# A change to a kernel

A Trainium2 kernel in Tile. Each change is traced through the code before it is run; then its result is given, and at the end why.

## The inputs

The reference program's inputs, by name, type and shape:

~~~text
L0_attn_x: float32 [8, 512, 256]
L0_attn_norm1_w: float32 [256]
L0_attn_norm2_w: float32 [256]
L0_attn_in_proj_w: float32 [1280, 256]
L0_attn_out_proj_w: float32 [256, 256]
L0_attn_fc_w: float32 [1024, 256]
L0_attn_proj_w: float32 [256, 1024]
L0_ffn_gate_w: float32 [8, 256]
L0_ffn_gate_b: float32 [8]
L0_ffn_w1: float32 [8, 256, 1024]
L0_ffn_b1: float32 [8, 1024]
L0_ffn_w3: float32 [8, 256, 1024]
L0_ffn_b3: float32 [8, 1024]
L0_ffn_w2: float32 [8, 512, 256]
L0_ffn_b2: float32 [8, 256]
L0_ffn_sw1: float32 [256, 1024]
L0_ffn_sb1: float32 [1024]
L0_ffn_sw3: float32 [256, 1024]
L0_ffn_sb3: float32 [1024]
L0_ffn_sw2: float32 [512, 256]
L0_ffn_sb2: float32 [256]
L1_attn_Wq: float32 [256, 1024]
L1_attn_Wk: float32 [256, 1024]
L1_attn_Wv: float32 [256, 512]
L1_attn_Wa: float32 [256, 8]
L1_attn_Wb: float32 [256, 8]
L1_attn_Wg: float32 [256, 512]
L1_attn_Wo: float32 [512, 256]
L1_attn_A_log: float32 [8]
L1_attn_dt_bias: float32 [8]
L1_attn_conv_q: float32 [1024, 4]
L1_attn_conv_k: float32 [1024, 4]
L1_attn_conv_v: float32 [512, 4]
L1_attn_o_norm_w: float32 [64]
L1_ffn_Wg: float32 [256, 1]
L1_ffn_Wq: float32 [256, 256]
L1_ffn_Wk: float32 [256, 256]
L1_ffn_Wv: float32 [256, 256]
L1_ffn_Wo: float32 [256, 256]
~~~

## The kernel

This version passes the check below. Parts that the changes do not touch are left out, as marked.

~~~python
import math
from contextlib import ExitStack
import numpy as np
import concourse.bacc as bacc
import concourse.bass as bass
import concourse.tile as tile
from concourse import mybir
from concourse.bass_utils import run_bass_kernel_spmd
from concourse._compat import with_exitstack
from concourse.masks import make_identity
F32 = mybir.dt.float32
R32 = mybir.dt.float32r
# ... lines 13 to 17 left out
PSUM = bass.MemoryType.PSUM
DRAM = bass.MemoryType.DRAM
P = 128
B, T, D = 8, 512, 256
NT = T // P
# ... lines 23 to 26 left out
SLOTS = 256
C1 = T // 2
H2, HD = 16, 16
H1, VD = 8, 64
CAP = B * T + SLOTS
TILES = (2 * B * T - E) // SLOTS + E
WCOLS = 2 * DK * I2 + I2 // 2 // P * D
def bc(ap, axis, n):
    ap = ap.unsqueeze(axis)
    shape = list(ap.shape)
    shape[axis] = n
    return ap.to_broadcast(shape)
class Pair:
    def __init__(self, pool, shape, name, **kw):
        tag = kw.pop("tag", name)
        self.hi = pool.tile(shape, R32, name=f"{name}_hi", tag=f"{tag}_hi", **kw)
        self.lo = pool.tile(shape, R32, name=f"{name}_lo", tag=f"{tag}_lo", **kw)
    def __getitem__(self, key):
        p = object.__new__(Pair)
        p.hi, p.lo = self.hi[key], self.lo[key]
        return p
@with_exitstack
def block(ctx: ExitStack, tc: tile.TileContext, a: dict, out: bass.AP, parts="ABCD"):
    nc = tc.nc
    V, S, G, TE = nc.vector, nc.scalar, nc.gpsimd, nc.tensor
# ... lines 52 to 54 left out
    ident = cst([P, P], "ident")
# ... lines 56 to 65 left out
        G.affine_select(out=ap, in_=ap, pattern=pattern, compare_op=op, fill=fill, base=base, channel_multiplier=cm)
# ... lines 67 to 82 left out
    def seq(ap):
        return ap.rearrange("(t p) d -> p t d", p=P)
    def rows(ap):
        return ap.rearrange("(c p) f -> p c f", p=P)
    dram = ctx.enter_context(tc.tile_pool(name="dram", bufs=1, space=DRAM))
# ... lines 88 to 90 left out
    slots = dram.tile([E * CAP, D], F32, name="slots")
    ye = dram.tile([TILES * SLOTS, D], F32, name="ye")
    def first_block():
        with ExitStack() as cx:
            wp = cx.enter_context(tc.tile_pool(name="a_w", bufs=1))
# ... lines 96 to 101 left out
            with tc.tile_pool(name="a_raw", bufs=3) as rp:
# ... lines 103 to 122 left out
            first = [wp.tile([P, T], F32, name=f"first{n}") for n in range(2)]
            for f in first:
                G.memset(f, 0.0)
            sm = cx.enter_context(tc.tile_pool(name="a_sm", bufs=3))
            tk = cx.enter_context(tc.tile_pool(name="a_tk", bufs=2))
            ch = cx.enter_context(tc.tile_pool(name="a_ch", bufs=2))
            big = cx.enter_context(tc.tile_pool(name="a_big", bufs=1))
            pm = cx.enter_context(tc.tile_pool(name="a_pm", bufs=6, space=PSUM))
# ... lines 131 to 134 left out
                    pt = pm.tile([P, T], F32, name=f"pt{n}_{c}", tag="pm")
# ... lines 136 to 140 left out
            X, Z, H, Y = {}, {}, {}, {}
# ... lines 142 to 156 left out
            def mix(b):
                hT = turn(H.pop(b), f"a{b}")
                Y[b] = y = Pair(ch, [P, DK, T], f"y{b}", tag="y")
                for c in range(DK):
                    def project(which):
                        ps = pm.tile([P, T], F32, name=f"pp{b}_{c}_{which}", tag="pm")
# ... lines 163 to 171 left out
                    dec = chan("a")
# ... lines 173 to 182 left out
                    ms = pm.tile([P, T], F32, name=f"ms{b}_{c}", tag="pm")
# ... lines 184 to 202 left out
            def join(b):
                z, y = Z[b], Y.pop(b)
                for t in range(NT):
                    ps = po.tile([P, D], F32, name=f"po{b}_{t}", tag="po")
                    products(ps, [(y[:, k, t * P : (t + 1) * P], wout[:, k]) for k in range(DK)])
                    V.scalar_tensor_tensor(z[:, t, :], ps, RES, z[:, t, :], ALU.mult, ALU.add)
                h = tk.tile([P, NT, D], F32, name=f"h2{b}", tag="h")
                ss = sm.tile([P, NT], F32, name=f"ss{b}", tag="ss")
                for t in range(NT):
                    S.activation(h[:, t, :], z[:, t, :], AF.Square, accum_out=ss[:, t : t + 1])
                S.activation(ss, ss, AF.Sqrt, bias=eps6, scale=1.0 / D)
                V.reciprocal(ss, ss)
                for t in range(NT):
                    V.tensor_scalar(h[:, t, :], z[:, t, :], ss[:, t : t + 1], None, ALU.mult)
                G.tensor_add(X[b], X[b], z)
                H[b] = h
# ... lines 219 to 223 left out
                    ps = pm.tile([P, T], F32, name=f"pf{b}_{f}", tag="pm")
# ... lines 225 to 246 left out
    slot = [cst([P, B, NT], f"slot{n}") for n in range(2)]
# ... lines 248 to 251 left out
    G.iota(first_slot, [[CAP, E]], base=0, channel_multiplier=0, allow_small_or_imprecise_dtypes=True)
# ... lines 253 to 268 left out
    def route(b, x, sm, tk, pm):
# ... lines 270 to 282 left out
            pt = pm.tile([P, T], F32, name=f"pbz{b}_{c}", tag="pm")
# ... lines 284 to 286 left out
        pl = pm.tile([P, P], F32, name=f"pl{b}", tag="pm")
# ... lines 288 to 292 left out
        pl = pm.tile([P, NT, 32], F32, name=f"plt{b}", tag="pm")
# ... lines 294 to 322 left out
        ps = pm.tile([P, NT + 1, E], F32, name=f"psl{b}", tag="pm")
        TE.matmul(ps, below, own, start=True, stop=False)
        TE.matmul(ps, ones, past, start=False, stop=True)
        old, new = free[b % 2], free[(b + 1) % 2]
# ... lines 327 to 335 left out
    def place(sm):
# ... lines 337 to 340 left out
        G.iota(pad, [[P, 2], [0, E]], base=0, channel_multiplier=1, allow_small_or_imprecise_dtypes=True)
# ... lines 342 to 350 left out
        step = sm.tile([P, E, n], F32, name="step", tag="step")
        G.iota(step, [[0, E], [SLOTS, n]], base=0, channel_multiplier=0, allow_small_or_imprecise_dtypes=True)
# ... lines 353 to 360 left out
        add = sm.tile([P, B * NT], F32, name="add", tag="add")
# ... lines 362 to 371 left out
        G.iota(num, [[1, TILES], [0, E]], base=0, channel_multiplier=0, allow_small_or_imprecise_dtypes=True)
        done = sm.tile([1, TILES, E], F32, name="done", tag="done")
# ... lines 374 to 387 left out
    def experts(row, table):
        with ExitStack() as cx:
            wp = cx.enter_context(tc.tile_pool(name="b_w", bufs=1))
            ring = cx.enter_context(tc.tile_pool(name="b_ring", bufs=2))
# ... lines 392 to 465 left out
            for kind, n in units():
# ... lines 467 to 469 left out
                else:
                    e = nc.sync.value_load(table[0:1, 0, n : n + 1], min_val=0, max_val=E - 1)
                    at = nc.sync.value_load(table[0:1, 1, n : n + 1], min_val=0, max_val=E * CAP - SLOTS)
# ... lines 473 to 481 left out
    def combine(b, row, tk):
# ... lines 483 to 489 left out
        for t in range(NT):
            for n in range(2):
# ... lines 492 to 494 left out
                V.scalar_tensor_tensor(x[:, t, :], g, weight[n][:, b, t : t + 1], x[:, t, :], ALU.mult, ALU.add)
        return x
    kTs = [dram.tile([P, H1, T], F32, name=f"kT{b}") for b in range(B)]
    qTs = [dram.tile([P, H1, T], F32, name=f"qT{b}") for b in range(B)]
    vTs = [dram.tile([P, H1 // 2, T], F32, name=f"vT{b}") for b in range(B)]
    gates = [dram.tile([NT, P, H1 * VD], F32, name=f"gates{b}") for b in range(B)]
    alphas = [dram.tile([NT, H1, P], F32, name=f"alphas{b}") for b in range(B)]
    x2 = [dram.tile([T, D], F32, name=f"x2_{b}") for b in range(B)]
    x3 = [dram.tile([T, D], F32, name=f"x3_{b}") for b in range(B)]
    dec = [cst([P, 3, NT, H1], f"dec{b}") for b in range(B)]
    qn = [cst([P, NT, H1], f"qn{b}") for b in range(B)]
    kn = [cst([P, NT, H1], f"kn{b}") for b in range(B)]
    bk = [cst([P, NT, H1], f"bk{b}") for b in range(B)]
    kd = [cst([P, NT, H1], f"kd{b}") for b in range(B)]
# ... lines 509 to 514 left out
    def projections(row):
        with ExitStack() as cx:
            wp = cx.enter_context(tc.tile_pool(name="c_w", bufs=1))
            wq = Pair(wp, [P, DK, H1 * P], "wq")
            wk = Pair(wp, [P, DK, H1 * P], "wk")
            wv = Pair(wp, [P, DK, H1 * VD], "wv")
            wg = Pair(wp, [P, DK, H1 * VD], "wg")
            wab = Pair(wp, [P, DK, 32], "wab")
            with tc.tile_pool(name="c_raw", bufs=2) as rp:
                for dst, n in ((wk, "gWk"), (wv, "gWv"), (wq, "gWq"), (wg, "gWg"), (wab, "gWab")):
                    for c in range(DK):
                        raw = rp.tile([P, dst.hi.shape[-1]], F32, name=f"raw{n}{c}", tag="raw")
                        nc.sync.dma_start(raw, a[n][c * P : (c + 1) * P, :])
                        S.copy(dst.hi[:, c], raw)
                        V.tensor_sub(dst.lo[:, c], raw, f32(dst.hi[:, c]))
            conv = wp.tile([P, 20, 4], F32, name="conv")
            nc.scalar.dma_start(conv, a["gconv"])
            dtb = wp.tile([P, H1], F32, name="dtb")
            nc.scalar.dma_start(dtb, a["gdt_bias"].partition_broadcast(P))
            na = wp.tile([P, H1], F32, name="na")
            nc.scalar.dma_start(na, a["gA_log"].partition_broadcast(P))
            S.activation(na, na, AF.Exp)
            V.tensor_scalar(na, na, -1.0, None, ALU.mult)
            onw = wp.tile([P, VD], F32, name="onw")
            nc.scalar.dma_start(onw, a["go_norm_w"].partition_broadcast(P))
            pick = wp.tile([P, 4, 32], F32, name="pick")
# ... lines 541 to 543 left out
            sm = cx.enter_context(tc.tile_pool(name="c_sm", bufs=2))
            tk = cx.enter_context(tc.tile_pool(name="c_tk", bufs=2))
            ch = cx.enter_context(tc.tile_pool(name="c_ch", bufs=3))
            pm = cx.enter_context(tc.tile_pool(name="c_pm", bufs=6, space=PSUM))
            po = cx.enter_context(tc.tile_pool(name="c_po", bufs=2, space=PSUM))
            def decays(b, xT):
# ... lines 550 to 554 left out
                S.copy(ab, ps)
                pab = po.tile([P, NT, 32], F32, name=f"pabt{b}", tag="po")
                for t in range(NT):
                    TE.transpose(pab[:, t, :], ab[:, t * P : (t + 1) * P], ident[:32, :32])
                beta = s3("beta")
                S.activation(beta, pab[:, :, H1 : 2 * H1], AF.Tanh, scale=0.5)
                V.tensor_scalar(beta, beta, 1.0, None, ALU.add)
                y, e, u, l, d = s3("sp_y"), s3("sp_e"), s3("sp_u"), s3("sp_l"), s3("sp_d")
                V.tensor_add(y, pab[:, :, 0:H1], bc(dtb, 1, NT))
                V.scalar_tensor_tensor(e, y, -1.0, y, ALU.mult, ALU.max)
                S.activation(e, e, AF.Exp, scale=-1.0)
                V.tensor_scalar(u, e, 1.0, None, ALU.add)
                S.activation(l, u, AF.Ln)
                V.tensor_scalar(u, u, -1.0, None, ALU.add)
# ... lines 569 to 574 left out
                V.scalar_tensor_tensor(l, y, 0.0, l, ALU.max, ALU.add)
                g = s3("g")
                V.tensor_mul(g, l, bc(na, 1, NT))
                ps = po.tile([P, 3, NT, H1], F32, name=f"pdec{b}", tag="po")
                for n, m in enumerate((le, gt, ones)):
                    TE.matmul(ps[:, n, :, :], m, g, start=True, stop=True)
                S.activation(dec[b], ps, AF.Exp)
                S.activation(u, g, AF.Exp)
                pt = po.tile([NT * H1, P], F32, name=f"pal{b}", tag="po")
                TE.transpose(pt, u, ident)
                al = sm.tile([NT * H1, P], F32, name=f"al{b}", tag="al")
                V.tensor_copy(al, pt)
                V.memset(al[:, 0:1], 0.0)
                nc.sync.dma_start(alphas[b].rearrange("t h p -> (t h) p"), al)
                return beta
            for b in range(B):
                x = combine(b, row, tk)
                nc.sync.dma_start(seq(x2[b]), x)
# ... lines 593 to 597 left out
                for t in range(NT):
                    V.tensor_scalar(z[:, t, :], x[:, t, :], mv[:, t, 0:1], rs[:, t : t + 1], ALU.subtract, ALU.mult)
                xT = Pair(tk, [P, DK, T], f"cxT{b}", tag="xT")
                for c in range(DK):
                    pt = pm.tile([P, T], F32, name=f"cpt{b}_{c}", tag="pm")
                    for t in range(NT):
                        TE.transpose(pt[:, t * P : (t + 1) * P], z[:, t, c * P : (c + 1) * P], ident)
                    S.copy(xT.hi[:, c], pt)
                    V.tensor_sub(xT.lo[:, c], pt, f32(xT.hi[:, c]))
                beta = decays(b, xT)
                ss = po.tile([P, T], F32, name=f"pss{b}", tag="po")
                def channels(dst, w, m, at, norm):
                    for n in range(m):
                        ps = pm.tile([P, T], F32, name=f"pc{b}_{at}_{n}", tag="pm")
                        products(ps, [(w[:, k, n * P : (n + 1) * P], xT[:, k]) for k in range(DK)])
                        y, y2 = (ch.tile([P, T], F32, name=f"c{v}{b}_{at}_{n}", tag=f"c{v}") for v in ("y", "y2"))
                        tap = [conv[:, at + n, j : j + 1] for j in range(4)]
                        S.activation(y, ps, AF.Copy, scale=tap[3])
                        S.activation(y2[:, 1:], ps[:, : T - 1], AF.Copy, scale=tap[2])
                        V.scalar_tensor_tensor(y[:, 2:], ps[:, : T - 2], tap[1], y[:, 2:], ALU.mult, ALU.add)
                        V.scalar_tensor_tensor(y2[:, 3:], ps[:, : T - 3], tap[0], y2[:, 3:], ALU.mult, ALU.add)
                        G.tensor_add(y[:, 1:], y[:, 1:], y2[:, 1:])
                        o = ch.tile([P, T], F32, name=f"co{b}_{at}_{n}", tag="co", bufs=4)
                        S.activation(o, y, AF.Silu)
                        nc.sync.dma_start(dst[b][:, n, :], o)
                        if norm is not None:
                            sq = ch.tile([P, T], F32, name=f"sq{b}_{at}_{n}", tag="sq", bufs=5)
                            G.tensor_mul(sq, o, o)
                            sqs.append(sq)
                            if n % 4 == 3:
                                j = norm + n // 4
                                for i in range(4):
                                    TE.matmul(ss[32 * i : 32 * i + 32, :], pick[:, j], sqs.pop(0), start=j == 0, stop=j == 3, tile_position=(0, 32 * i))
                sqs = []
                channels(kTs, wk, 8, 8, 0)
                channels(vTs, wv, 4, 16, None)
                channels(qTs, wq, 8, 0, 2)
                for t in range(NT):
                    ps = pm.tile([P, H1, VD], F32, name=f"pg{b}_{t}", tag="pm")
                    products(ps, [(xT[:, k, t * P : (t + 1) * P], wg[:, k]) for k in range(DK)])
                    gate = ch.tile([P, H1, VD], F32, name=f"gate{b}_{t}", tag="gate")
                    S.activation(gate, ps, AF.Silu)
                    G.tensor_mul(gate, gate, bc(onw, 1, H1))
                    nc.sync.dma_start(gates[b][t], gate)
                s_ = ch.tile([P, T], F32, name=f"ssc{b}", tag="ssc", bufs=1)
                S.copy(s_, ss)
                pt = pm.tile([P, NT, 4, 32], F32, name=f"psst{b}", tag="pm")
                for t in range(NT):
                    TE.transpose(pt[:, t], s_[:, t * P : (t + 1) * P], ident)
                n2 = sm.tile([P, NT, 4, 4], F32, name=f"n2_{b}", tag="n2")
                V.tensor_scalar(n2, pt[:, :, :, 0:4].rearrange("p t i j -> p t j i"), 1e-12, None, ALU.max)
                kk = n2[:, :, 0:2].rearrange("p t j i -> p t (j i)")
                qq = n2[:, :, 2:4].rearrange("p t j i -> p t (j i)")
                S.activation(kn[b], kk, AF.Sqrt)
                S.activation(qn[b], qq, AF.Sqrt)
                V.reciprocal(qn[b], qn[b])
                V.reciprocal(bk[b], kk)
                V.tensor_mul(bk[b], bk[b], beta)
                V.tensor_mul(kd[b], bk[b], dec[b][:, 1])
    def recurrence():
        with ExitStack() as cx:
            wp = cx.enter_context(tc.tile_pool(name="r_w", bufs=1))
            wo = Pair(wp, [P, H1 * VD // P, D], "gwo")
            with tc.tile_pool(name="r_raw", bufs=2) as rp:
                raw = rp.tile([P, H1 * VD // P, D], F32, name="rawo")
                nc.sync.dma_start(raw, rows(a["gWo"]))
                S.copy(wo.hi, raw)
                V.tensor_sub(wo.lo, raw, f32(wo.hi))
            blocks = dram.tile([2, NT, H1, 4, 32, 32], F32, name="blocks")
            turned = dram.tile([2, NT, H1, 4, 32, 32], F32, name="turned")
            ups = [wp.tile([P, NT, H1, P], F32, name=f"up{n}") for n in range(2)]
# ... lines 669 to 761 stand in the diff
                for h in range(H1):
# ... lines 763 to 849 stand in the diff
                oq = un.tile([P, H1, VD], F32, name=f"oq{b}_{t}", tag="oq", bufs=1)
                S.activation(oq, o, AF.Square)
                ms = sm.tile([P, H1], F32, name=f"oms{b}_{t}", tag="oms")
                V.tensor_reduce(ms, oq, AX.X, ALU.add)
# ... lines 854 to 862 stand in the diff
                for c in range(H1 // 2):
                    TE.transpose(pt[:, c, :], gate[:, 2 * c : 2 * c + 2, :], ident)
# ... lines 865 to 900 stand in the diff
        with ExitStack() as cx:
            wp = cx.enter_context(tc.tile_pool(name="d_w", bufs=1))
            wq, wk, wv, wo = (Pair(wp, [P, DK, D], f"m{n}") for n in ("wq", "wk", "wv", "wo"))
            with tc.tile_pool(name="d_raw", bufs=2) as rp:
                for dst, n in ((wq, "mWq"), (wk, "mWk"), (wv, "mWv"), (wo, "mWo")):
                    raw = rp.tile([P, DK, D], F32, name=f"raw{n}", tag="raw")
                    nc.sync.dma_start(raw, rows(a[n]))
                    S.copy(dst.hi, raw)
                    V.tensor_sub(dst.lo, raw, f32(dst.hi))
            gate_row = wp.tile([P, D], F32, name="gate_row")
            nc.scalar.dma_start(gate_row, a["mWg"].partition_broadcast(P))
            unity = wp.tile([P, P], R32, name="unity")
            V.tensor_copy(unity, ones)
            qs = [wp.tile([P, H2, C1], R32, name=f"qs{n}") for n in range(2)]
            ks = [wp.tile([P, H2, C1], R32, name=f"ks{n}") for n in range(2)]
            for q in qs:
                G.memset(f32(q), 0.0)
            for k in ks:
                G.memset(f32(k[64:]), 0.0)
                G.memset(f32(k[64:66]), 1.0)
            vs = [wp.tile([P, 2, H2, 32], F32, name=f"vs{n}") for n in range(2)]
            for v in vs:
                G.memset(v, 0.0)
                G.memset(v[:, :, :, HD : HD + 1], 1.0)
            zero = wp.tile([1, D], F32, name="zero_row")
            G.memset(zero, 0.0)
            sorted_ = [dram.tile([T, D], F32, name=f"sorted{b}") for b in range(B)]
            attended = [dram.tile([C1 + 1, D], F32, name=f"attended{b}") for b in range(B)]
            parts_ = [dram.tile([2, 2, H2, HD, C1], F32, name=f"parts{n}") for n in range(2)]
            maxima = [dram.tile([2, H2, C1], F32, name=f"maxima{n}") for n in range(2)]
            for t in attended:
                nc.scalar.dma_start(t[C1 : C1 + 1, :], zero)
            sm = cx.enter_context(tc.tile_pool(name="d_sm", bufs=3))
            tk = cx.enter_context(tc.tile_pool(name="d_tk", bufs=2))
            pp = cx.enter_context(tc.tile_pool(name="d_pp", bufs=2, space=PSUM))
            px = cx.enter_context(tc.tile_pool(name="d_px", bufs=4, space=PSUM))
            pv = cx.enter_context(tc.tile_pool(name="d_pv", bufs=1, space=PSUM))
            NS = C1 // P
            X, GATE, ROW = {}, {}, {}
            def choose(b):
# ... lines 941 to 948 left out
                GATE[b] = gate = sm.tile([P, NT], F32, name=f"gate{b}", tag="gate", bufs=4)
                for t in range(NT):
                    V.tensor_scalar(z[:, t, :], x[:, t, :], mv[:, t, 0:1], rs[:, t : t + 1], ALU.subtract, ALU.mult)
                    V.scalar_tensor_tensor(tmp[:, t, :], z[:, t, :], 1.0, gate_row, ALU.mult, ALU.mult, accum_out=gate[:, t : t + 1])
                S.activation(gate, gate, AF.Exp, scale=-1.0)
                V.tensor_scalar(gate, gate, 1.0, None, ALU.add)
                V.reciprocal(gate, gate)
                hi = sm.tile([P, NT], R32, name=f"gate_hi{b}", tag="gate_hi")
                V.tensor_copy(hi, gate)
                lo = sm.tile([P, NT], F32, name=f"gate_lo{b}", tag="gate_lo")
                V.tensor_sub(lo, gate, f32(hi))
                dg = [tk.tile([P, NT, P], R32, name=f"dg{b}_{n}", tag=f"dg{n}", bufs=1) for n in range(2)]
                for d, g in zip(dg, (f32(hi), lo)):
                    for t in range(NT):
                        S.activation(d[:, t, :], ident, AF.Copy, scale=g[:, t : t + 1])
                ps = pp.tile([P, T], F32, name=f"pgt{b}", tag="pp")
                for n in range(2):
                    TE.matmul(ps, unity, dg[n], start=n == 0, stop=n == 1)
                row = tk.tile([P, T], F32, name=f"row{b}", tag="row")
                S.copy(row, ps)
# ... lines 969 to 971 left out
                for t in range(NT):
                    g = gate[:, t : t + 1]
                    own, n = slice(t * P, (t + 1) * P), (t + 1) * P
                    if t:
                        V.tensor_scalar(c[:, : t * P], row[:, : t * P], g, 0.0, ALU.is_ge, ALU.add, accum_out=rank[:, t, 0:1])
                    if t < NT - 1:
                        V.tensor_scalar(c[:, n:], row[:, n:], g, 0.0, ALU.is_gt, ALU.add, accum_out=rank[:, t, 1:2])
                    V.scalar_tensor_tensor(c[:, own], row[:, own], g, earlier, ALU.is_equal, ALU.mult)
                    V.scalar_tensor_tensor(c[:, own], row[:, own], g, c[:, own], ALU.is_gt, ALU.add, accum_out=rank[:, t, 2:3])
                r = sm.tile([P, NT], F32, name=f"ranks{b}", tag="ranks")
                V.tensor_reduce(r, rank, AX.X, ALU.add)
# ... lines 983 to 991 left out
            def project(b):
                z = tk.tile([P, NS, D], F32, name=f"cz{b}", tag="cz")
                nc.sync.dma_start(z, seq(sorted_[b][0:C1, :]))
                cT = Pair(tk, [P, DK, C1], f"cT{b}", tag="cT")
                pt = pp.tile([P, DK, C1], F32, name=f"pcz{b}", tag="pp")
                for c in range(DK):
                    for s in range(NS):
                        TE.transpose(pt[:, c, s * P : (s + 1) * P], z[:, s, c * P : (c + 1) * P], ident)
                S.copy(cT.hi, pt)
                V.tensor_sub(cT.lo, pt, f32(cT.hi))
                for n, (w, scale) in enumerate(((wq, 0.25), (wk, 1.0))):
                    ps = pp.tile([P, 2, C1], F32, name=f"pqk{b}_{n}", tag="pp")
# ... lines 1004 to 1007 left out
                    V.scalar_tensor_tensor(o.lo, ps, scale, f32(o.hi), ALU.mult, ALU.subtract)
                    for j, h in enumerate((o.hi, o.lo)):
                        nc.sync.dma_start(parts_[b % 2][n, j].rearrange("(m h) d q -> (h d) m q", m=2), f32(h))
                for dst, n, order in ((qs, 0, (0, 0, 1, 1)), (ks, 1, (0, 1, 0, 1))):
                    for i, j in enumerate(order):
                        nc.sync.dma_start(f32(dst[b % 2][16 * i : 16 * i + 16]), parts_[b % 2][n, j].rearrange("h d q -> d h q"))
                ps = pp.tile([P, NS, D], F32, name=f"pv{b}", tag="pp")
# ... lines 1015 to 1017 left out
            def attend(b):
                q, k, v = qs[b % 2], ks[b % 2], vs[b % 2]
                mx = sm.tile([P, NS, H2], F32, name=f"mx{b}", tag="mx")
                for s in range(NS):
                    for h in range(0, H2, 2):
                        ps = px.tile([P, 2, C1], F32, name=f"ps{b}_{s}_{h}", tag="px")
                        for j in range(2):
                            TE.matmul(ps[:, j], q[:64, h + j, s * P : (s + 1) * P], k[:64, h + j], start=True, stop=True)
                        V.tensor_reduce(mx[:, s, h : h + 2], ps, AX.X, ALU.max, negate=True)
                pt = pp.tile([H2, NS, P], F32, name=f"pmx{b}", tag="pp")
                for s in range(NS):
                    TE.transpose(pt[:, s], mx[:, s], ident)
                m = Pair(sm, [H2, C1], f"m{b}", tag="m")
                S.copy(m.hi, pt.rearrange("h s q -> h (s q)"))
                V.tensor_sub(m.lo, pt.rearrange("h s q -> h (s q)"), f32(m.hi))
                for j, h in enumerate((m.hi, m.lo)):
# ... lines 1034 to 1036 left out
                for g in range(0, 4, 2):
                    po = pv.tile([P, 2, C1], F32, name=f"po{b}_{g}", tag="pv", bufs=2)
                    for gg in range(2):
                        for s in range(NS):
                            es = []
                            for j in range(0, 4, 2):
                                h = 4 * (g + gg) + j
                                ps = px.tile([P, 2, C1], F32, name=f"pst{b}_{h}_{s}", tag="px")
                                for i in range(2):
                                    TE.matmul(ps[:, i], k[:, h + i, s * P : (s + 1) * P], q[:, h + i], start=True, stop=True)
                                e = tk.tile([P, 2, C1], F32, name=f"e{b}_{h}_{s}", tag="e", bufs=4)
                                S.activation(e, ps, AF.Exp)
                                es.append(e)
                            for j in range(4):
                                h = 4 * (g + gg) + j
                                TE.matmul(po[32 * j : 32 * j + 32, gg], v[:, s, h], es[j // 2][:, j % 2], start=s == 0, stop=s == NS - 1, tile_position=(0, 32 * j))
# ... lines 1053 to 1055 left out
                for s in range(NS):
                    pt = pp.tile([P, H2, 32], F32, name=f"pto{b}_{s}", tag="pp")
                    for g in range(4):
                        TE.transpose(pt[:, 4 * g : 4 * g + 4, :], oT[:, g, s * P : (s + 1) * P], ident)
                    V.reciprocal(den[:, s], pt[:, :, HD])
                    V.tensor_mul(o[:, s], pt[:, :, 0:HD], bc(den[:, s], 2, HD))
                pt = pp.tile([P, DK, C1], F32, name=f"pto{b}", tag="pp")
                for c in range(DK):
                    for s in range(NS):
                        TE.transpose(pt[:, c, s * P : (s + 1) * P], o[:, s, 8 * c : 8 * c + 8], ident)
                aT = Pair(tk, [P, DK, C1], f"aT{b}", tag="aT", bufs=1)
                S.copy(aT.hi, pt)
                V.tensor_sub(aT.lo, pt, f32(aT.hi))
# ... lines 1069 to 1072 left out
                S.copy(y, ps)
                nc.sync.dma_start(seq(attended[b][0:C1, :]), y)
            def finish(b):
                x, gate, back_ = X.pop(b), GATE.pop(b), ROW.pop(b)
                for t in range(NT):
                    g = tk.tile([P, D], F32, name=f"dgot{b}_{t}", tag="got", bufs=4)
                    G.indirect_dma_start(g, None, attended[b], bass.IndirectOffsetOnAxis(ap=back_[:, t : t + 1], axis=0))
                    V.scalar_tensor_tensor(x[:, t, :], g, gate[:, t : t + 1], x[:, t, :], ALU.mult, ALU.add)
                nc.sync.dma_start(seq(out[b]), x)
# ... lines 1082 to 1095 left out
    elif "B" in parts:
        with ExitStack() as cx:
            sm = cx.enter_context(tc.tile_pool(name="a_sm", bufs=3))
            tk = cx.enter_context(tc.tile_pool(name="a_tk", bufs=2))
            pm = cx.enter_context(tc.tile_pool(name="a_pm", bufs=6, space=PSUM))
# ... lines 1101 to 1105 left out
    if "B" in parts:
        with tc.tile_pool(name="a_place", bufs=1) as sm:
# ... lines 1108 to 1110 left out
    if parts[-1] == "A" or parts[-1] == "B":
        with tc.tile_pool(name="c_x", bufs=2) as tk:
# ... lines 1113 to 1128 left out
    else:
        with tc.tile_pool(name="c_x", bufs=2) as tk:
# ... lines 1131 to 1170 left out
~~~

## The check

Each version is built for the chip and then run in the instruction-level simulator with its race detector on. The run must end, and the outputs must be finite and agree with the reference within bounds. A version can fail by a data race, a semaphore race, a deadlock, NaN or inf, wrong values, a read of memory that it has not written, or a refusal by the build. The simulator fills memory that was never written with NaN and refuses most reads of bytes that still belong to an earlier tile. Tile gives a tile its slot at its first write; tiles of one tag take their slots in the order in which the code first writes them, while other ready work may be reordered; a deadlock over slots is found when the kernel is built. The race detector takes semaphore waits and drains, with what follows from them, as order. Queue order serves between TensorE's matmuls and transposes, except in the row-tile case below; on another engine it does not order a compute instruction's write after an earlier compute instruction's read, whatever the distance. It also counts as data races, when nothing orders them, two engines on one PSUM bank and 32-partition quadrant, reads included; two matmuls from different row tiles of one tiling mode into one bank and quadrant; and two Pool instructions in which different Q7 cores both read or both write the same 16 partitions, the cores being counted from each operand's start partition. A wait on an engine's compute instruction covers its earlier compute instructions. Most reads of SBUF or PSUM bytes last written under another tensor's name are refused, padding included.

## Change 1, to the kernel above

~~~diff
--- before.py
+++ after.py
@@ -669,93 +669,96 @@
             lo = wp.tile([P, NT, H1, 64], F32, name="lo")
             for u in (*ups, lo):
                 G.memset(u, 0.0)
-            unit = wp.tile([P, 32, 32], F32, name="unit")
-            G.memset(unit, 0.0)
-            G.memset(unit.rearrange("p i j -> p (i j)")[:, ::33], 1.0)
             ld = cx.enter_context(tc.tile_pool(name="r_ld", bufs=2))
             at = cx.enter_context(tc.tile_pool(name="r_at", bufs=1))
             un = cx.enter_context(tc.tile_pool(name="r_un", bufs=2))
             sm = cx.enter_context(tc.tile_pool(name="r_sm", bufs=2))
             pa = cx.enter_context(tc.tile_pool(name="r_pa", bufs=2, space=PSUM))
             pq = cx.enter_context(tc.tile_pool(name="r_pq", bufs=4, space=PSUM))
+            idle = []
+            def spare(n=1):
+                for _ in range(n):
+                    while idle:
+                        try:
+                            next(idle[0])
+                            break
+                        except StopIteration:
+                            idle.pop(0)
             def decayed(b, t, what):
                 al = ld.tile([P, H1 * P], F32, name=f"al{what}{b}_{t}", tag="al")
                 nc.sync.dma_start(al, alphas[b][t].rearrange("h p -> (h p)").partition_broadcast(P))
-                e = un.tile([P, H1, P], F32, name=f"e{what}{b}_{t}", tag="e")
                 first = un.tile([P, H1, P], F32, name=f"first{what}{b}_{t}", tag="first", bufs=1)
                 G.tensor_mul(first, bc(ident, 1, H1), bc(bk[b][:, t, :], 2, P))
-                V.tensor_tensor_scan(e.rearrange("p h t -> p (h t)"), al, first.rearrange("p h t -> p (h t)"), 0.0, ALU.mult, ALU.add)
-                return e
+                e = un.tile([P, H1, P], F32, name=f"e{what}{b}_{t}", tag="e")
+                def scan():
+                    V.tensor_tensor_scan(e.rearrange("p h t -> p (h t)"), al, first.rearrange("p h t -> p (h t)"), 0.0, ALU.mult, ALU.add)
+                return e, scan
             def load(b, t, src, tag, n=H1):
                 k = ld.tile([P, n, P], F32, name=f"{tag}{b}_{t}", tag=tag)
                 nc.sync.dma_start(k, src[b][:, :, t * P : (t + 1) * P])
                 return k
-            def gram(b):
-                ring = b % 2
-                ATs[b] = []
-                for t in range(NT):
-                    e = decayed(b, t, "a")
-                    kT = load(b, t, kTs, "kTa")
-                    yield
-                    pk = pa.tile([P, H1, P], F32, name=f"pk{b}_{t}", tag="pa")
-                    for h in range(H1):
-                        TE.matmul(pk[:, h, :], kT[:, h, :], kT[:, h, :], start=True, stop=True)
-                    yield
-                    AT = at.tile([P, H1, P], F32, name=f"AT{b}_{t}", tag=f"AT{t}")
-                    V.tensor_mul(AT, pk, e)
-                    ATs[b].append(AT)
-                    for n in range(4):
-                        s = slice(32 * n, 32 * n + 32)
-                        nc.scalar.dma_start(blocks[ring, t, :, n].rearrange("h i c -> i h c"), AT[s, :, s])
-                    yield
+            AT, L = {}, {}
+            def load_gram(b, t):
+                L["g", b, t] = load(b, t, kTs, "kTa"), *decayed(b, t, "a")
+            def gram(b, t):
+                kT, e, scan = L.pop(("g", b, t))
+                scan()
+                pk = pa.tile([P, H1, P], F32, name=f"pk{b}_{t}", tag="pa")
+                for h in range(H1):
+                    TE.matmul(pk[:, h, :], kT[:, h, :], kT[:, h, :], start=True, stop=True)
+                AT[b, t] = A = at.tile([P, H1, P], F32, name=f"AT{b}_{t}", tag="AT", bufs=6)
+                V.tensor_mul(A, pk, e)
+                for n in range(4):
+                    s = slice(32 * n, 32 * n + 32)
+                    nc.sync.dma_start(blocks[b % 2, t, :, n].rearrange("h i c -> i h c"), A[s, :, s])
             def substitute(b):
                 up, ring = ups[b % 2], b % 2
                 A = at.tile([P, 32, 32], F32, name=f"A{b}", tag="A")
-                nc.scalar.dma_start(A, blocks[ring].rearrange("t h n i c -> (t h n) i c"))
+                nc.sync.dma_start(A, blocks[ring].rearrange("t h n i c -> (t h n) i c"))
                 W = at.tile([P, 32, 32], F32, name=f"W{b}", tag="W")
                 tmp = at.tile([P, 32, 32], F32, name=f"tmp{b}", tag="tmp")
-                G.tensor_copy(W, unit)
+                G.memset(W, 0.0)
+                G.memset(W.rearrange("p i j -> p (i j)")[:, ::33], 1.0)
                 yield
                 for i in range(31):
                     n, m = i + 1, 31 - i
                     V.tensor_mul(tmp[:, :n, :m], bc(A[:, i, i + 1 :], 1, n), bc(W[:, :n, i], 2, m))
                     V.tensor_sub(W[:, :n, i + 1 :], W[:, :n, i + 1 :], tmp[:, :n, :m])
                     yield
-                nc.scalar.dma_start(turned[ring].rearrange("t h n i c -> (t h n) i c"), W)
+                nc.sync.dma_start(turned[ring].rearrange("t h n i c -> (t h n) i c"), W)
                 for n in range(4):
                     s = slice(32 * n, 32 * n + 32)
-                    for t in range(NT):
-                        nc.scalar.dma_start(up[s, t, :, s], turned[ring, t, :, n].rearrange("h i c -> i h c"))
-                yield
+                    nc.sync.dma_start(up[s, :, :, s].rearrange("i t h c -> i (t h) c"), turned[ring, :, :, n].rearrange("t h i c -> i (t h) c"))
+                yield "moved"
                 for n, c in ((0, 0), (1, 32), (2, 0)):
                     s = slice(32 * n, 32 * n + 32)
                     V.transpose(lo[s, :, :, c : c + 32].rearrange("p t h c -> p (t h) c"), up[s, :, :, s].rearrange("p t h c -> p (t h) c"))
                     yield
             def join(b, t):
-                up, AT = ups[b % 2], ATs[b][t]
-                m1 = un.tile([P, H1, 64], F32, name=f"m1_{b}_{t}", tag="m1")
+                up, A = ups[b % 2], AT.pop((b, t))
+                m1 = un.tile([P, H1, 32], F32, name=f"m1_{b}_{t}", tag="m1")
                 pm = pq.tile([P, H1, 32], F32, name=f"pm{b}_{t}", tag="pq")
                 for h in range(H1):
                     for j in range(0, P, 64):
-                        TE.matmul(pm[j + 32 : j + 64, h, :], AT[j : j + 32, h, j + 32 : j + 64], lo[j : j + 32, t, h, 0:32], start=True, stop=True, tile_position=(j, j + 32))
+                        TE.matmul(pm[j + 32 : j + 64, h, :], A[j : j + 32, h, j + 32 : j + 64], lo[j : j + 32, t, h, 0:32], start=True, stop=True, tile_position=(j, j + 32))
                 for j in range(0, P, 64):
-                    S.copy(m1[j + 32 : j + 64, :, 0:32], pm[j + 32 : j + 64])
+                    S.copy(m1[j + 32 : j + 64], pm[j + 32 : j + 64])
                 yield
                 pl = pq.tile([P, H1, 32], F32, name=f"pl{b}_{t}", tag="pq")
                 for h in range(H1):
-                    TE.matmul(pl[32:64, h, :], up[32:64, t, h, 32:64], m1[32:64, h, 0:32], start=True, stop=True, tile_position=(32, 32))
+                    TE.matmul(pl[32:64, h, :], up[32:64, t, h, 32:64], m1[32:64, h, :], start=True, stop=True, tile_position=(32, 32))
                 S.activation(lo[32:64, t, :, 0:32], pl[32:64], AF.Copy, scale=-1.0)
                 pu = pq.tile([P, H1, 32], F32, name=f"pu{b}_{t}", tag="pq")
                 for h in range(H1):
                     for j in range(0, P, 64):
-                        TE.matmul(pu[j : j + 32, h, :], m1[j + 32 : j + 64, h, 0:32], up[j + 32 : j + 64, t, h, j + 32 : j + 64], start=True, stop=True, tile_position=(j + 32, j))
+                        TE.matmul(pu[j : j + 32, h, :], m1[j + 32 : j + 64, h, :], up[j + 32 : j + 64, t, h, j + 32 : j + 64], start=True, stop=True, tile_position=(j + 32, j))
                 for j in range(0, P, 64):
                     S.activation(up[j : j + 32, t, :, j + 32 : j + 64], pu[j : j + 32], AF.Copy, scale=-1.0)
                 yield
                 pm = pq.tile([P, H1, 64], F32, name=f"pmm{b}_{t}", tag="pq")
                 for h in range(H1):
-                    TE.matmul(pm[64:, h, :], AT[0:64, h, 64:], lo[0:64, t, h, :], start=True, stop=True, tile_position=(0, 64))
-                m2 = un.tile([P, H1, 64], F32, name=f"m2_{b}_{t}", tag="m2")
+                    TE.matmul(pm[64:, h, :], A[0:64, h, 64:], lo[0:64, t, h, :], start=True, stop=True, tile_position=(0, 64))
+                m2 = un.tile([P, H1, 64], F32, name=f"m2_{b}_{t}", tag="m2", bufs=1)
                 S.copy(m2[64:], pm[64:])
                 yield
                 pu = pq.tile([P, H1, 64], F32, name=f"puu{b}_{t}", tag="pq")
@@ -763,87 +766,95 @@
                     TE.matmul(pu[:64, h, :], m2[64:, h, :], up[64:, t, h, 64:], start=True, stop=True, tile_position=(64, 0))
                 S.activation(up[:64, t, :, 64:], pu[:64], AF.Copy, scale=-1.0)
                 yield
-            def solve(b):
-                yield from gram(b)
-                yield from substitute(b)
-                for t in range(NT):
-                    yield from join(b, t)
             def by_head(dst, src, scale):
                 for h in range(H1):
                     S.activation(dst[:, h, :], src[:, h, :], AF.Copy, scale=scale[:, h : h + 1])
-            STATE = {}
-            def advance(b, t, x):
-                up, state = ups[b % 2], STATE.get("s") if t else None
-                e = decayed(b, t, "o")
-                kT, qT, vT = load(b, t, kTs, "kTo"), load(b, t, qTs, "qTo"), load(b, t, vTs, "vTo", H1 // 2)
+            def sv(b, t, tag, **kw):
+                return un.tile([P, H1, VD], F32, name=f"{tag}{b}_{t}", tag=tag, **kw)
+            def pv(b, t, what):
+                return pq.tile([P, H1, VD], F32, name=f"{what}{b}_{t}", tag="pq")
+            def load_tile(b, t):
+                k, q, v = load(b, t, kTs, "kTo"), load(b, t, qTs, "qTo"), load(b, t, vTs, "vTo", H1 // 2)
                 gate = ld.tile([P, H1, VD], F32, name=f"rgate{b}_{t}", tag="rgate")
                 nc.sync.dma_start(gate, gates[b][t])
-                def sv(tag, **kw):
-                    return un.tile([P, H1, VD], F32, name=f"{tag}{b}_{t}", tag=tag, **kw)
-                def pv(what):
-                    return pq.tile([P, H1, VD], F32, name=f"{what}{b}_{t}", tag="pq")
-                gam = bc(dec[b][:, 0, t, :], 2, VD)
-                o, r = sv("o"), sv("r")
-                if state is not None:
-                    ps = pv("pks")
-                    for h in range(H1):
-                        TE.matmul(ps[:, h, :], kT[:, h, :], state[:, h, :], start=True, stop=True)
-                    ks = sv("ks", bufs=1)
-                    V.tensor_mul(ks, ps, gam)
-                pt = pv("ptv")
+                x = ld.tile([P, D], F32, name=f"rx{b}_{t}", tag="rx")
+                nc.sync.dma_start(x, x2[b][t * P : (t + 1) * P, :])
+                L["o", b, t] = k, q, v, gate, x, *decayed(b, t, "o")
+            def ready(b, t):
+                kT, qT, vT, gate, x, e, scan = L["o", b, t]
+                scan()
+                pt = pv(b, t, "ptv")
                 for c in range(H1 // 2):
                     TE.transpose(pt[:, 2 * c : 2 * c + 2, :], vT[:, c, :], ident)
+                r = sv(b, t, "r")
                 by_head(r, pt, kn[b][:, t, :])
-                if state is not None:
-                    V.tensor_sub(r, r, ks)
-                yield
-                pk = pa.tile([P, H1, P], F32, name=f"pqk{b}_{t}", tag="pa")
-                for h in range(H1):
-                    TE.matmul(pk[:, h, :], kT[:, h, :], qT[:, h, :], start=True, stop=True)
-                QK = un.tile([P, H1, P], F32, name=f"QK{b}_{t}", tag="QK")
-                V.tensor_mul(QK, pk, e)
-                yield
-                ps = pv("pw")
-                for h in range(H1):
-                    TE.matmul(ps[:, h, :], up[:, t, h, :], r[:, h, :], start=True, stop=True)
-                w = sv("w")
-                S.copy(w, ps)
-                if t < NT - 1:
-                    wd = sv("wd")
-                    V.tensor_mul(wd, ps, bc(kd[b][:, t, :], 2, VD))
-                yield
+                K = None
                 if t < NT - 1:
                     pt = pa.tile([P, H1, P], F32, name=f"ptk{b}_{t}", tag="pa")
                     for h in range(H1):
                         TE.transpose(pt[:, h, :], kT[:, h, :], ident)
                     K = un.tile([P, H1, P], F32, name=f"K{b}_{t}", tag="K")
                     S.copy(K, pt)
+                L["r", b, t] = r, K
+            state = {}
+            def advance(b, t):
+                up = ups[b % 2]
+                kT, qT, vT, gate, x, e, _ = L.pop(("o", b, t))
+                r, K = L.pop(("r", b, t))
+                old = state["s"] if t else None
+                gam = bc(dec[b][:, 0, t, :], 2, VD)
+                o = sv(b, t, "o")
+                if t:
+                    ps = pv(b, t, "pks")
+                    for h in range(H1):
+                        TE.matmul(ps[:, h, :], kT[:, h, :], old[:, h, :], start=True, stop=True)
+                    ks = sv(b, t, "ks", bufs=1)
+                    V.tensor_mul(ks, ps, gam)
+                    V.tensor_sub(r, r, ks)
+                    spare()
+                pk = pa.tile([P, H1, P], F32, name=f"pqk{b}_{t}", tag="pa")
+                for h in range(H1):
+                    TE.matmul(pk[:, h, :], kT[:, h, :], qT[:, h, :], start=True, stop=True)
+                QK = un.tile([P, H1, P], F32, name=f"QK{b}_{t}", tag="QK")
+                V.tensor_mul(QK, pk, e)
+                spare()
                 yield
-                if state is not None:
-                    ps = pv("pqs")
+                pw = pv(b, t, "pw")
+                for h in range(H1):
+                    TE.matmul(pw[:, h, :], up[:, t, h, :], r[:, h, :], start=True, stop=True)
+                if t < NT - 1:
+                    wd = sv(b, t, "wd", bufs=1)
+                    V.tensor_mul(wd, pw, bc(kd[b][:, t, :], 2, VD))
+                w = sv(b, t, "w")
+                S.copy(w, pw)
+                spare()
+                if t:
+                    ps = pv(b, t, "pqs")
                     for h in range(H1):
-                        TE.matmul(ps[:, h, :], qT[:, h, :], state[:, h, :], start=True, stop=True)
+                        TE.matmul(ps[:, h, :], qT[:, h, :], old[:, h, :], start=True, stop=True)
                     V.tensor_mul(o, ps, gam)
+                    spare()
                 yield
                 if t < NT - 1:
-                    ps = pv("pst")
+                    ps = pv(b, t, "pst")
                     for h in range(H1):
                         TE.matmul(ps[:, h, :], K[:, h, :], wd[:, h, :], start=True, stop=True)
-                    STATE["s"] = new = sv("state")
-                    if state is None:
+                    state["s"] = new = sv(b, t, "state")
+                    if t:
+                        G.tensor_mul(new, old, bc(dec[b][:, 2, t, :], 2, VD))
+                        V.tensor_add(new, new, ps)
+                    else:
                         V.tensor_copy(new, ps)
-                    else:
-                        G.tensor_mul(new, state, bc(dec[b][:, 2, t, :], 2, VD))
-                        V.tensor_add(new, new, ps)
-                yield
-                ps = pv("pow")
+                    spare()
+                ps = pv(b, t, "pow")
                 for h in range(H1):
                     TE.matmul(ps[:, h, :], QK[:, h, :], w[:, h, :], start=True, stop=True)
-                if state is None:
+                if t:
+                    V.tensor_add(o, o, ps)
+                else:
                     V.tensor_copy(o, ps)
-                else:
-                    V.tensor_add(o, o, ps)
-                out_.append(finish(b, t, o, gate, x))
+                spare()
+                done.append(finish(b, t, o, gate, x))
                 yield
             def finish(b, t, o, gate, x):
                 G.tensor_mul(gate, o, gate)
@@ -854,9 +865,10 @@
                 V.tensor_mul(ms, ms, qn[b][:, t, :])
                 V.tensor_mul(ms, ms, qn[b][:, t, :])
                 S.activation(ms, ms, AF.Sqrt, bias=eps5, scale=1.0 / VD)
+                spare()
+                yield
                 V.reciprocal(ms, ms)
                 V.tensor_mul(ms, ms, qn[b][:, t, :])
-                yield
                 by_head(gate, gate, ms)
                 yield
                 pt = pq.tile([P, H1 // 2, P], F32, name=f"pto{b}_{t}", tag="pq")
@@ -865,36 +877,91 @@
                 oT = Pair(un, [P, H1 // 2, P], f"oT{b}_{t}", tag="oT", bufs=1)
                 S.copy(oT.hi, pt)
                 V.tensor_sub(oT.lo, pt, f32(oT.hi))
+                spare()
                 yield
                 ps = pq.tile([P, D], F32, name=f"py{b}_{t}", tag="pq")
                 products(ps, [(oT[:, c], wo[:, c]) for c in range(H1 // 2)])
-                V.tensor_add(x[:, t, :], ps, x[:, t, :])
-                if t == NT - 1:
-                    nc.sync.dma_start(seq(x3[b]), x)
+                V.tensor_add(x, ps, x)
+                nc.sync.dma_start(x3[b][t * P : (t + 1) * P, :], x)
                 yield
-            ATs, out_ = {}, []
-            def step(g):
-                try:
-                    next(g)
-                    return True
-                except StopIteration:
-                    return False
-            for _ in solve(0):
+            done = []
+            def go(*gens):
+                for g in gens:
+                    next(g, None)
+            for t in range(NT):
+                load_gram(0, t)
+                gram(0, t)
+            for _ in substitute(0):
                 pass
+            J = {(0, t): join(0, t) for t in range(NT)}
+            for t in range(2):
+                for _ in J[0, t]:
+                    pass
+            load_tile(0, 0)
+            ready(0, 0)
             for b in range(B):
-                x = ld.tile([P, NT, D], F32, name=f"rx{b}", tag="rx")
-                nc.sync.dma_start(x, seq(x2[b]))
-                ahead = solve(b + 1) if b < B - 1 else iter(())
-                pace = iter([6] * 2 + [4] * 9 + [0] * 3 + [1] * 8 + [2] * 6)
-                for t in range(NT):
-                    for _ in advance(b, t, x):
-                        for _ in range(next(pace)):
-                            step(ahead)
-                        if out_ and not step(out_[0]):
-                            out_.pop(0)
-                for _ in ahead:
-                    pass
-            for g in out_:
+                more = b < B - 1
+                J |= {(b + 1, t): join(b + 1, t) for t in range(NT)} if more else {}
+                sub = substitute(b + 1) if more else iter(())
+                nxt = [(b, t + 1) for t in range(NT - 1)] + [(b + 1, 0)]
+                for t in range(NT):
+                    step = advance(b, t)
+                    if t < NT - 1 or more:
+                        load_tile(*nxt[t])
+                    if t == 0 and more:
+                        load_gram(b + 1, 0)
+                    go(step)
+                    go(*done[:1])
+                    if t == 0:
+                        if more:
+                            gram(b + 1, 0)
+                            load_gram(b + 1, 1)
+                        go(J[b, 2])
+                    elif t == 1:
+                        if more:
+                            gram(b + 1, 3)
+                            next(sub)
+                            idle.append(sub)
+                        go(J[b, 2])
+                    elif t == 2:
+                        go(J[b, 3])
+                    elif more:
+                        go(J[b + 1, 0], J[b + 1, 1])
+                    go(step)
+                    go(*done[:1])
+                    if t == 0:
+                        if more:
+                            gram(b + 1, 1)
+                            load_gram(b + 1, 2)
+                        go(J[b, 2])
+                    elif t == 1:
+                        go(J[b, 3])
+                    elif t == 2:
+                        go(J[b, 3])
+                    elif more:
+                        go(J[b + 1, 0], J[b + 1, 1])
+                    go(*done[:1])
+                    if t < NT - 1 or more:
+                        ready(*nxt[t])
+                    go(step)
+                    if t == 0:
+                        if more:
+                            gram(b + 1, 2)
+                            load_gram(b + 1, 3)
+                        go(J[b, 2])
+                    elif t == 1:
+                        go(J[b, 3])
+                    elif t == 3 and more:
+                        go(J[b + 1, 0], J[b + 1, 1])
+                        go(J[b + 1, 0], J[b + 1, 1])
+                    if len(done) > 1 or not more and t == NT - 1:
+                        for g in done[:-1]:
+                            for _ in g:
+                                pass
+                        done[:] = done[-1:]
+                    if t == 2:
+                        spare(40)
+            for g in done:
                 for _ in g:
                     pass
     def chosen_attention(load_x):
~~~

### Trace

1. The hunks in order.
 - `unit` is removed. `idle`/`spare` are added. In `decayed`, the scan becomes a closure `scan()` run later. `first` (tag "first", `bufs=1`) is still written at once, and `e` (tag "e", pool `un`, 2 slots) is written only in `scan()`.
 - `gram` is split into `load_gram(b, t)` and `gram(b, t)`. AT tiles share tag "AT" with `bufs=6`. Block DMAs move from scalar to sync.
 - `substitute`: W is built by two memsets, and the 16 DMAs into `up` become 4.
 - `join`: `m1` narrows to 32 columns, `m2` gets `bufs=1`, and AT is popped from a dict.
 - `advance` is split into `load_tile`, `ready` and a three-step `advance`. `wd` gets `bufs=1`, and `rx` becomes [P, D] per tile.
 - `finish` has moved yields and writes x3 by row tile.
 - The driver is a hand-written schedule.

2. Removing `unit`. Its only printed reader was `G.tensor_copy(W, unit)`. Now `G.memset(W, 0.0)` and a memset of `[:, ::33]` fill W: 1024 elements at stride 33 give indices 0, 33, ..., 1023, the 32 diagonal places. Both start at partition 0, so the same Q7 core serves the same partitions. Closed.

3. The merged DMA. `up[s, :, :, s]` has t stride 8*128 = 1024 and h stride 128, so (t h) is one dimension of 32 at step 128. On `turned[ring, :, :, n]`, t steps 8*4096 and h steps 4096, which also merges. Partitions remain in dim 0. Each DMA has 32*32 runs of 128 bytes, far under the Trainium skill's 65,535 descriptors per engine. Closed.

4. `m1`. The copy writes `m1[j + 32 : j + 64]`, all 32 columns, and the readers take `m1[32:64, h, :]` and `m1[j + 32 : j + 64, h, :]`. Every byte read is written. Closed.

5. Does `substitute(b+1)` overwrite the single `lo` before `J[b,3]` has read it? `sub` enters `idle` at t=1, first phase, after one `next`. Before its three transposes come 31 loop yields and "moved". From there to t=2's second phase, the spares are about 2 in step two of t=1, 2 in step three, 2 in step one of t=2, 2 in step two, and a few from `finish`: about a dozen. `J[b,3]` gets its four resumptions at t=1 phases two and three and t=2 phases one and two. The transposes come no sooner than `spare(40)` at the end of t=2. Those 40 plus the dozen exceed the 35 left, so `sub` is finished before `J[b+1,0]` starts at t=3. Closed.

6. Are joins complete before `up` is read? `J[b,2]` is resumed three times at t=0 and once at t=1, before `advance(b,2)`. `J[b,3]` ends at t=2, before t=3. `J[b+1,0]` and `J[b+1,1]` get four resumptions at t=3. Closed.

7. AT slots. At b=0, t=0, four tiles of b are written, with 0 and 1 already joined. Tiles (1,0) and (1,1) fill slots five and six; (1,2) and (1,3) take those of (0,0) and (0,1). Six suffice.

8. `m2` with one slot. At t=3, `J[b+1,0]` and `J[b+1,1]` run together, so m2 of the second is written in code before `puu` of the first has read m2 of the first. Does that lock? The first's `puu` needs only its own m2 and a "pq" slot. With four slots, `pmm` of the second holds one and earlier tiles are freed by readers already issued. The `puu` matmul is ready work that can go ahead of the waiting copy. Closed.

9. `first` with one slot, now that the scan is deferred. The writer is `G.tensor_mul(first, ...)` in `decayed`; the only reader is `scan()`. In the prologue, `load_gram(0, t)` is followed at once by `gram(0, t)`, and `load_tile(0, 0)` by `ready(0, 0)`, so each `first` is released before the next is written.

10. The first trip of the main loop, b=0, t=0, `more` true:
 - `load_tile(*nxt[t])` is `load_tile(0, 1)`. It writes `firsto0_1`, which takes the sole slot. Its reader is the scan in `ready(0, 1)`, late in the trip.
 - `load_gram(b + 1, 0)` writes `firsta1_0`, which must wait for that slot, hence for the scan of `eo0_1`.
 - `gram(b + 1, 0)` runs `scan()`, first write of `ea1_0`, reading `firsta1_0`.
 - `gram(b + 1, 1)` writes `ea1_1`, and only then does `ready(*nxt[t])` write `eo0_1`.

11. Can the scheduler pull the scan of `eo0_1` forward? Its inputs `al` and `firsto0_1` are present and tag "e" has two slots. Yet tiles of one tag are first written in code order, and in tag "e" that order is `ea1_0`, `ea1_1`, `eo0_1`. So `eo0_1` waits for `ea1_0`; `ea1_0` waits for `firsta1_0`; `firsta1_0` waits for the slot of `firsto0_1`; and that is released only by the scan writing `eo0_1`. The ring is closed, and reordering other ready work does not touch it. The order in tag "first" (`firsto0_1` before `firsta1_0`) is likewise fixed, so the pair cannot be exchanged.

12. Does tag "al" show the same? It has two slots: `alo0_1` and `ala1_0` sit together, and `ala1_1` is loaded after the scan of `ea1_0`. That count holds by itself; only "first" has too few.

13. Space. AT grows from 16 to 24 KiB a partition, while `unit` (4), `rx` (6), `m1` (2), `m2` (2) and `wd` (2) shrink. The sum falls, so no refusal for space is expected from these.

14. Weighing. The arithmetic and the schedule of joins, `lo` and AT hold up. The fault is the single "first" slot held from `load_tile` to `ready` across a `load_gram`/`gram` pair whose scan must come first in tag "e". It depends on no timing and arises in the first trip, so slot allocation at the build should find no way forward. The forecast is a deadlock.

Verdict before the run: it deadlocks (chance of passing: 8 in 100).

### Result

The version deadlocked.

~~~text
DeadlockException: Deadlock detected!
Tile firsta1_0_22044 (needed by I-22045, InstTensorTensor from kernel.py::691) is waiting for a slot of tag 'first' of pool 'r_un' (bufs=1); all of that tag's slots are held by firsto0_1_22037.
If the tiles on a line above must be live at the same time, raise bufs= for their tag or give some of them another tag.
  line 1234, in kernel: with tile.TileContext(nc) as tc:
~~~

## Trying a fix

Steps 10 and 11 found it: `firsta1_0` waits at line 691 for tag 'first' of `r_un`, whose bufs=1 slot `firsto0_1` holds. A repair must supply the second slot that tag "al", written and read alongside, already has; this keeps the early product and deferred scan.

~~~diff
--- before.py
+++ after.py
@@ -688,5 +688,5 @@
                 al = ld.tile([P, H1 * P], F32, name=f"al{what}{b}_{t}", tag="al")
                 nc.sync.dma_start(al, alphas[b][t].rearrange("h p -> (h p)").partition_broadcast(P))
-                first = un.tile([P, H1, P], F32, name=f"first{what}{b}_{t}", tag="first", bufs=1)
+                first = un.tile([P, H1, P], F32, name=f"first{what}{b}_{t}", tag="first", bufs=2)
                 G.tensor_mul(first, bc(ident, 1, H1), bc(bk[b][:, t, :], 2, P))
                 e = un.tile([P, H1, P], F32, name=f"e{what}{b}_{t}", tag="e")
~~~

At most two products await scans in code order: `firsto0_1` with one gram's tile, later `firsta1_3` with `firsto0_2`. The slot adds 4 KiB a partition, while the change had shrunk the printed tiles by 8 KiB, so space should hold. `rgate` and `rx` briefly want a third slot at t=1, but `finish(0, 0)` can release theirs without the waiting loads. A fault hidden behind this one remains the main risk. Chance of passing: 80 in 100.

The patched version deadlocked.

~~~text
DeadlockException: Deadlock detected!
Tile rgate0_2_22254 (needed by I-22255, InstDMACopy from kernel.py::779) is waiting for a slot of tag 'rgate' of pool 'r_ld' (bufs=2); all of that tag's slots are held by rgate0_0_21990, rgate0_1_22031.
If the tiles on a line above must be live at the same time, raise bufs= for their tag or give some of them another tag.
  line 1234, in kernel: with tile.TileContext(nc) as tc:
~~~

### A second try, on top of the first

The 'first' fault is gone; the first forecast wrongly trusted waiting loads to let `finish` pass. At t=1, `load_tile(0, 2)` writes `rgate0_2` at line 779 before `go(*done[:1])` starts `finish(0, 0)`, the last reader of `rgate0_0`; `rgate0_1` awaits `advance(0, 1)`. So three gates live at once in bufs=2. The change's early `load_tile` set this off. `rx`, read at the end of `finish`, has the same count. Raising both to three keeps the early loads. As step 8 noted, at t=3 the paired resumptions write the second `m2` before `puu` reads the first, with bufs=1. Resuming each join twice in turn avoids that without a slot.

~~~diff
--- before.py
+++ after.py
@@ -776,7 +776,7 @@
             def load_tile(b, t):
                 k, q, v = load(b, t, kTs, "kTo"), load(b, t, qTs, "qTo"), load(b, t, vTs, "vTo", H1 // 2)
-                gate = ld.tile([P, H1, VD], F32, name=f"rgate{b}_{t}", tag="rgate")
+                gate = ld.tile([P, H1, VD], F32, name=f"rgate{b}_{t}", tag="rgate", bufs=3)
                 nc.sync.dma_start(gate, gates[b][t])
-                x = ld.tile([P, D], F32, name=f"rx{b}_{t}", tag="rx")
+                x = ld.tile([P, D], F32, name=f"rx{b}_{t}", tag="rx", bufs=3)
                 nc.sync.dma_start(x, x2[b][t * P : (t + 1) * P, :])
                 L["o", b, t] = k, q, v, gate, x, *decayed(b, t, "o")
@@ -953,6 +953,6 @@
                         go(J[b, 3])
                     elif t == 3 and more:
-                        go(J[b + 1, 0], J[b + 1, 1])
-                        go(J[b + 1, 0], J[b + 1, 1])
+                        go(J[b + 1, 0], J[b + 1, 0])
+                        go(J[b + 1, 1], J[b + 1, 1])
                     if len(done) > 1 or not more and t == NT - 1:
                         for g in done[:-1]:
~~~

With these lines, each printed tag of the recurrence has a free slot at every first write in code order: three suffice for `rgate` and `rx`, since `done[:-1]` is drained each trip, and one for `m2`. The slots add 2 and 1 KiB; with 4 for "first", the printed total stays about 1 KiB below the version that passes. A race or wrong value that the build errors hid is the remaining risk. Chance of passing: 80 in 100.

The patched version passed the check.

The pass confirms that two slots for `first` and three each for `rgate` and `rx`, with the reordered joins, let the build finish and the outputs agree; it was not run on a chip. The two patches together cure both faults for 7 KiB a partition and give up the alternation of the two joins over their last resumptions. The second slot for `first` was not the only possible repair: with the multiply moved into `scan()`, one slot would suffice in code order, but the early product would be lost. Neither the `rx` nor the `m2` hunk is proven necessary.

## Why change 1 failed

The rule that decides the case is the stated one on slots: a tile gets its slot at its first write, in code order within a tag. Before the change, `decayed` ran the scan right after the multiply, so each `first` was released before the next was written.

The second fault follows from the same rule together with `tc.manual_schedule`, under which `recurrence()` runs and each engine issues its instructions in the order written. A tag has a free slot at every first write in code order if it has one slot for the new tile and one for each earlier tile whose last use is in that writing instruction itself or stands later in the code; with fewer than those that stand later need, the build rests on a later release being brought forward. That other work may be reordered is no promise that a release written later is brought forward; the second run shows that it was not. Before the change, `advance` loaded its own gate, and seven yields there let the previous `finish` end, so two slots served; `rx` was one tile per `b`.

On a chip. The build stops while the instructions are being ordered, so no program exists and nothing reaches a chip.

The trace in hindsight. Steps 10 and 11 decided the first message. Step 11's leg through the order in tag "e" rests on the stated slot rule and is not printed in the message; the missing slot holds in code order without it.

The trace weighed the three tags that `decayed` uses and left `rgate` and `rx` uncounted, though `load_tile` moves their writes ahead of `finish`. So the words of step 12 that only "first" has too few slots are false beyond those three tags, and step 14, which names one fault, missed the second. Step 8 let a later read go ahead of a waiting copy; there the `puu` matmul is TensorE's and the copy ScalarE's, so the read does not stand behind the copy.

Recounted: `sub` has 36 yields, 35 after the first `next`, and the sum of step 13 falls by 8 KiB, of which the patched version takes back 7. That version passes with the removal of `unit`, the merged DMAs, the narrow `m1` and the six AT slots as the change wrote them.

To carry over. When a change moves a tile's first write earlier or its last read later, or lowers a tag's `bufs`, count the slots of every tag concerned in code order: at each first write, one for the new tile and one for each earlier tile with a reader still pending, the writing instruction itself included. Do not count on a later release being brought forward.
